# A change to a kernel

A Trainium2 kernel in raw Bass. Each change is traced through the code before it is run; then its result is given, and at the end why.

## The inputs

From the reference program:

~~~python
kernel_name = 'mk_lm_tower_d2_tok_ids256_r4_b534eb'
~~~

The reference program's inputs, by name, type and shape:

~~~text
x: int32 [16, 256]
itok_BS_0_63: int32 [16, 256]
L0_tok_move_table: float32 [250, 128]
L0_tok_pp_table: float32 [256, 32]
L0_tok_W: float32 [64, 160]
L0_tok_b: float32 [64]
L0_attn_Wk1: float32 [64, 64]
L0_attn_bk1: float32 [64]
L0_attn_Wk2: float32 [64, 64]
L0_attn_bk2: float32 [64]
L0_attn_Wq1: float32 [64, 64]
L0_attn_bq1: float32 [64]
L0_attn_Wq2: float32 [64, 64]
L0_attn_bq2: float32 [64]
L0_attn_Wv: float32 [64, 64]
L0_attn_bv: float32 [64]
L0_attn_ln_w: float32 [64]
L0_attn_ln_b: float32 [64]
L0_attn_Wo: float32 [64, 64]
L0_attn_bo: float32 [64]
L0_ffn_Wr: float32 [64, 8]
L0_ffn_br: float32 [8]
L0_ffn_ln_g: float32 [8, 64]
L0_ffn_ln_b: float32 [8, 64]
L0_ffn_W1: float32 [8, 64, 256]
L0_ffn_b1: float32 [8, 256]
L0_ffn_W2: float32 [8, 256, 64]
L0_ffn_b2: float32 [8, 64]
L1_attn_Wq: float32 [4, 64, 64]
L1_attn_Wk: float32 [4, 64, 64]
L1_attn_Wv: float32 [4, 64, 64]
L1_attn_Wo: float32 [4, 64, 64]
L1_attn_bo: float32 [4, 64]
L1_attn_ln1_g: float32 [4, 64]
L1_attn_ln1_b: float32 [4, 64]
L1_attn_W1: float32 [4, 64, 256]
L1_attn_b1: float32 [4, 256]
L1_attn_W2: float32 [4, 256, 64]
L1_attn_b2: float32 [4, 64]
L1_attn_ln2_g: float32 [4, 64]
L1_attn_ln2_b: float32 [4, 64]
L1_ffn_Wg: float32 [8, 64]
L1_ffn_bg: float32 [8]
L1_ffn_W1: float32 [8, 256, 64]
L1_ffn_b1: float32 [8, 256]
L1_ffn_W2: float32 [8, 64, 256]
L1_ffn_b2: float32 [8, 64]
~~~

## The kernel

This version passes the check below. Parts that the changes do not touch are left out, as marked.

~~~python
from contextlib import ExitStack
import concourse.bass as bass
from concourse import mybir
ALU = mybir.AluOpType
ACT = mybir.ActivationFunctionType
F32 = mybir.dt.float32
BF16 = mybir.dt.bfloat16
I32 = mybir.dt.int32
AX_X = mybir.AxisListType.X
P = 128
D = 64
S = 256
B = 16
G = 4
U = 2
GC = 512
UC = 1024
UT = 16
E = 8
HID = 256
LAYERS = 4
DH = 8
EPS = 1e-5
PHASES = 64
MAGIC = 0x5F1FFFF9
NEWTON_A, NEWTON_B = 0.703952253, 2.38924456
# ... lines 27 to 33 stand in the diff
        self.count = [0] * 8
        self.at = {}
    def add(self, key, bank):
        self.at[key] = (bank, self.count[bank])
        self.count[bank] += 1
def plan_psum():
# ... lines 40 to 65 left out
    for g in range(G):
        plan.add(("v0", g), g % 2)
        for h in range(2):
            for jb in range(2):
                plan.add(("score", g, h, jb), 2 + 2 * h + jb)
        if 1 <= g < 3:
            plan.add(("ret", g - 1), 6 + (g - 1) % 2)
    for what, g, b in (("ret", 2, 6), ("xt", 0, 0), ("xt", 1, 7), ("o0", 0, 0), ("o0", 1, 7), ("ret", 3, 1),
                       ("xt", 2, 6), ("xt", 3, 7), ("o0", 2, 0), ("o0", 3, 1)):
        plan.add(("xt", 1, g) if what == "xt" else (what, g), b)
    def prepare(m, u, banks):
# ... lines 77 to 80 left out
        for n, key in enumerate(keys):
            plan.add(key, banks[n % len(banks)])
# ... lines 83 to 92 left out
PAIRS = E // 2
STEPS = G * E
class Step:
    def __init__(self, m, u, pair, n):
        self.m, self.n, self.s, self.g = m, n, n // 2, 2 * u + n % 2
        self.ring = n % 2
        self.e = 2 * pair + self.s
        self.t = 2 * PAIRS * 4 * m + PAIRS * 4 * u + 4 * pair + n
        self.first = self.t < 2
        self.very_first = self.t == 0
# ... lines 103 to 111 stand in the diff
    def __init__(self, n):
        self.n, self.done = n, n + 1
        self.g, self.layer = n % G, n // G
        self.ring = n % 2
        self.last = self.layer == LAYERS - 1
def job_at(t, stage):
    return Job(t - stage) if 0 <= t - stage < JOBS else None
def bank_before(t, what, nth=1):
    at = [n for n, (w, _, _, k) in enumerate(BEAT) if w == what and k == nth][0]
    for back in range(1, 4 * len(BEAT)):
        ago, n = divmod(at - back, len(BEAT))
        name, stage, bank, k = BEAT[n]
        m = t + ago - stage
        if bank == BEAT[at][2] and 0 <= m < JOBS:
            return name, PER_JOB[name] * m + k
    return None, 0
class Chain:
    def __init__(self, eng, sem):
        self.eng, self.sem, self.n = eng, sem, 0
    def __call__(self, ins):
        ins.then_inc(self.sem, 1)
        self.n += 1
        return ins
    def settle(self):
        self.eng.wait_ge(self.sem, self.n)
def lm_tower(nc, a, out):
    use = plan_psum()
    ctx = ExitStack()
    with ctx:
        def sb(name, shape, dt=F32):
            return ctx.enter_context(nc.sbuf_tensor(name, shape, dt))
# ... lines 143 to 149 stand in the diff
        Cen = sb("Cen", [P, G * GC])
        Rest = sb("Rest", [P, G * GC])
        XT = sb("XT", [P, G * GC])
        mom = sb("mom", [P, G * E, 3])
        stat = sb("stat", [P, 4, G * E])
        Ph = sb("Ph", [P, G, 4 * GC])
# ... lines 156 to 158 left out
        Gk = sb("Gk", [P, 2, 2, GC])
        ff = Gk[:, :, :, :].rearrange("p a b c -> p (a b c)")[:, 0:LAYERS * (HID + P)].rearrange(
            "p (l c) -> p l c", l=LAYERS)
        Turn = Rest
        Sc = sb("Sc", [P, 2, 4, 384])
        Vt = sb("Vt", [P, G, GC])
        Hd = sb("Hd", [P, 2, 2, 2, GC])
        XE = Ph[:, 3, :]
        Acc = Rest
        w1all = Hd[0:D, :, :, :, :].rearrange("p a b c d -> p (a b c d)")[:, 0:E * HID]
        Tmp = sb("Tmp", [P, GC])
        Wb = sb("Wb", [P, 2, GC])
        Yt = Wb
        Qe = Ph[:, 0, :].rearrange("p (n c) -> p n c", n=G)
# ... lines 173 to 180 stand in the diff
        rt = sb("rt", [P, 8, UT])
        comb = sb("comb", [P, 16, 16])
        combr = sb("combr", [P, 16, 16])
        comb3 = sb("comb3", [P, 16, 3, 16], BF16)
        CT = sb("CT", [P, G * GC], BF16)
        ident = sb("ident", [P, P])
        identb = sb("identb", [P, P], BF16)
# ... lines 188 to 193 stand in the diff
        epos_i = sb("epos_i", [P, UT], I32)
        epos = sb("epos", [P, UT])
        prio_i = sb("prio_i", [P, UT * E], I32)
        prio = sb("prio", [P, UT * E])
        turn = sb("turn", [P, 8])
# ... lines 199 to 201 left out
        ppT = sb("ppT", [32, S])
# ... lines 203 to 214 left out
        rows0 = rows[:, 0:2 * D].rearrange("p (n d) -> p n d", n=2)
        bdg = sb("bdg", [P, 2, 2 * E])
        rowg = rows[:, 2 * D:2 * D + 2 * E].rearrange("p (n e) -> p n e", n=2)
        b2col = sb("b2col", [P, 2, E])
        b1all = sb("b1all", [P, 2, E, 2])
# ... lines 220 to 229 stand in the diff
        psum_full = [sem(f"psum_full{b}") for b in range(8)]
# ... lines 231 to 237 stand in the diff
        l1_means = [sem(f"l1_means{w}") for w in range(2)]
        centred = [sem(f"centred{w}") for w in range(2)]
        normed = [sem(f"normed{w}") for w in range(2)]
        w1m_in = [sem(f"w1m_in{m}") for m in range(2)]
        w2m_in = [sem(f"w2m_in{m}") for m in range(2)]
        out_done = sem("out_done")
        zeros_ready, consts_ready, ident_ready = sem("zeros_ready"), sem("consts_ready"), sem("ident_ready")
        pool_step, dve_step, act_step = sem("pool_step"), sem("dve_step"), sem("act_step")
        iota_ready, b1all_in, select_ready = sem("iota_ready"), sem("b1all_in"), sem("select_ready")
        tables_ready, onehot_ready = sem("tables_ready"), sem("onehot_ready")
        tab_lhs_ready = sem("tab_lhs_ready")
        means_ready, cen_ready, xn_ready = sem("means_ready"), sem("cen_ready"), sem("xn_ready")
        frac_ready, cs_ready, hx_ready = sem("frac_ready"), sem("cs_ready"), sem("hx_ready")
        gap_ready, tanh_ready = sem("gap_ready"), sem("tanh_ready")
        w1_scaled, comb_ready, b1_in = sem("w1_scaled"), sem("comb_ready"), sem("b1_in")
        up_made, up_read = sem("up_made"), sem("up_read")
# ... lines 254 to 259 stand in the diff
            eng.wait_ge(psum_full[b], n + 1)
        def taken(eng, key):
            b, n = use[key]
            eng.wait_ge(psum_free[b], n + 1)
        def bank_free(key):
# ... lines 265 to 267 left out
            return bank[b]
        def made(ins, key):
            ins.then_inc(psum_full[use[key][0]], 1)
        def read(ins, key):
            ins.then_inc(psum_free[use[key][0]], 1)
        def ps(key):
# ... lines 274 to 279 stand in the diff
        def l1_taken(eng, what, job):
            n = PER_JOB[what]
            eng.wait_ge(l1_read[what], n * job.n + n)
        def l1_reused(eng, what, job):
            if job.n >= 2:
                eng.wait_ge(l1_made[what], PER_JOB[what] * (job.n - 1))
# ... lines 286 to 290 left out
        def gslice(g):
            return slice(g * GC, (g + 1) * GC)
        def gsl(t, g):
            return t[:, gslice(g)]
        def usl(t, u):
            return t[:, u * UC:(u + 1) * UC].rearrange("p (t d) -> p t d", d=D)
        def tiles(t, g):
            return gsl(t, g).rearrange("p (t d) -> p t d", d=D)
        def row(ap, n=E):
            return ap.unsqueeze(1).broadcast_to([P, n, D])
        def wide(ap, n, d=D):
            return ap.unsqueeze(2).broadcast_to([P, n, d])
        @block.sync
        def _(sp):
            sp.dma_start(mtT[:, :], a["move_tableT"]).then_inc(tab_in, 16)
            sp.dma_start(tokW[:, :], a["tok_WT"][0:P, :]).then_inc(tab_in, 16)
            sp.dma_start(ppW[:, :], a["tok_WT"][P:P + 32, :]).then_inc(tab_in, 16)
            sp.dma_start(ppT[:, :], a["pp_tableT"]).then_inc(tab_in, 16)
            sp.dma_start(tokb[0:96, :], a["tok_b"].partition_broadcast(96)).then_inc(tab_in, 16)
            for g in range(G):
                sl = slice(g * UC, (g + 1) * UC)
                sp.dma_start(tok_i[:, sl], a["x"][sl].partition_broadcast(P)).then_inc(tok_in[g], 16)
                sp.dma_start(pp_i[0:96, sl], a["itok"][sl].partition_broadcast(96)).then_inc(tok_in[g], 16)
            def expert_weights(m):
                src = a[f"w1e{m}"].rearrange("e p c -> p e c")
                sp.dma_start(w1m[:, :, 0:HID + (m == 0)], src).then_inc(w1m_in[m], 16)
                sp.dma_start(w2m[:, :, :], a[f"w2e{m}"].rearrange("e p c -> p e c")).then_inc(w2m_in[m], 16)
# ... lines 318 to 329 stand in the diff
            for layer in range(LAYERS):
                sp.dma_start(ff[:, layer, HID:HID + P].rearrange("p (c d) -> p c d", c=2),
                             a["l1_W2"][layer].rearrange("(c p) d -> p c d", c=2)).then_inc(l1w_in, 16)
            sp.wait_ge(up_made, 4 * STEPS)
            sp.wait_ge(down_made, STEPS)
            expert_weights(1)
            for g in range(G):
                taken(sp, ("at", 1, g))
                for h in range(2):
                    for jb in range(2):
                        dst = out[4 * g + 2 * h + jb].rearrange("(j p) d -> p j d", p=P)
                        src = gsl(Hs, g).rearrange("p (b j k d) -> p b j k d", b=2, j=2, k=2)[:, jb, :, h, :]
                        sp.dma_start(dst, src).then_inc(out_done, 16)
            sp.wait_ge(out_done, 16 * B)
        @block.gpsimd
        def _(pool):
            step = Chain(pool, pool_step)
            gp = nc.gpsimd
            step(gp.iota(iota_i[:, :], [[0, 1]], base=0, channel_multiplier=1))
            step(gp.iota(epos_i[:, :], [[0, 4], [P, 2], [0, 2]], base=1, channel_multiplier=1))
            step(gp.iota(prio_i[:, :], [[0, UT], [-1, E]], base=E, channel_multiplier=0))
            step.settle()
            step(gp.tensor_copy(epos[:, :], epos_i[:, :]))
            step(gp.tensor_copy(prio[:, :], prio_i[:, :]))
            gp.tensor_copy(iota_f[:, 0:1], iota_i[:, :]).then_inc(iota_ready, 1)
            gp.memset(bd0[:, :, :], 0.0)
            gp.memset(bdg[:, :, :], 0.0)
            gp.memset(w_enc1[:, :, :], 0.0)
            gp.memset(w_enc2[:, :, :], 0.0)
            gp.memset(onescol[:, :], 1.0).then_inc(zeros_ready, 1)
            step(gp.memset(ident[:, :], 0.0))
            step(gp.memset(select[:, :, :], 0.0))
            step(gp.memset(headmask[:, :], 1.0))
            step(gp.memset(causal[:, :], 1.0))
            step.settle()
            gp.affine_select(out=ident[:, :], in_=ident[:, :], compare_op=ALU.not_equal, fill=1.0, base=0,
                             pattern=[[-1, P]], channel_multiplier=1).then_inc(ident_ready, 1)
            hm = headmask[:, :].rearrange("p (b c) -> p b c", c=DH)
            step(gp.affine_select(out=hm, in_=hm, compare_op=ALU.is_ge, fill=0.0, base=0,
                                  pattern=[[-DH, P // DH], [0, DH]], channel_multiplier=1))
            step.settle()
            step(gp.affine_select(out=hm, in_=hm, compare_op=ALU.is_ge, fill=0.0, base=DH - 1,
                                  pattern=[[DH, P // DH], [0, DH]], channel_multiplier=-1))
            for c in (0, 2):
# ... lines 374 to 381 stand in the diff
            gp.tensor_copy(identb[:, :], ident[:, :]).then_inc(consts_ready, 1)
            for part in range(3):
                sel = select[:, :, :].rearrange("p e (h d) -> p e h d", h=2)
                ins = gp.affine_select(out=sel, in_=sel, compare_op=ALU.not_equal, fill=1.0, base=-16 * part,
                                       pattern=[[-1, E], [-E, 2], [0, D]], channel_multiplier=1)
# ... lines 387 to 392 left out
            for u in range(U):
                pool.wait_ge(xn_ready, ln_count(0, u))
                step(gp.tensor_tensor(usl(Hs, u), usl(Hs, u), usl(Xs, u), ALU.add))
                step.settle()
                gp.tensor_tensor(usl(Hs, u), usl(Hs, u), row(rows0[:, 1, :], UT), ALU.add).then_inc(hx_ready, 1)
        @block.scalar
        def _(act):
            ac = nc.scalar
# ... lines 401 to 403 left out
            for h in range(2):
                hs = slice(h * D, (h + 1) * D)
                act.dma_start(w_enc1[hs, h, :], a["enc1"]).then_inc(enc_in, 16)
                act.dma_start(w_enc2[hs, h, :], a["enc2"][h]).then_inc(enc_in, 16)
                act.dma_start(bd0[hs, :, hs], a["Wvo"]).then_inc(enc_in, 16)
                act.dma_start(bdg[hs, :, h * E:(h + 1) * E], a["gates"]).then_inc(enc_in, 16)
# ... lines 410 to 413 left out
            act.dma_start(rows1[:, :, :, :].rearrange("p l w d -> p (l w d)"),
                          a["l1_rows"].partition_broadcast(P)).then_inc(l1_in, 16)
            for h in range(2):
                act.dma_start(b2c[h * D:(h + 1) * D, :],
                              a["l1_rows"].rearrange("(l w d) -> d l w", l=LAYERS, w=2)[:, :, 1]).then_inc(l1_in, 16)
            def xt_out(t, g):
                key = ("xt", t, g)
                full(act, key)
                if t == 0:
                    read(ac.copy(gsl(XT, g), ps(key)[:, :]), key)
                else:
                    read(ac.activation(gsl(XT, g), ps(key)[:, :], ACT.Identity, scale=v_ln0[:, 0:1],
                                       bias=v_ln0[:, 1:2]), key)
            def embed_out(g):
                full(act, ("embed", g))
                read(ac.copy(gsl(XT, g), ps(("embed", g))[:, :]), ("embed", g))
            embed_out(0)
            for g in range(G):
# ... lines 432 to 434 left out
                read(ac.copy(gsl(Hs, g), ps(("rows", g))[:, :]), ("rows", g))
                act.wait_ge(w1m_in[0], 16)
                for e in (2 * g, 2 * g + 1):
                    ac.activation(w1m[:, e, 0:HID], w1m[:, e, 0:HID], ACT.Copy,
                                  scale=w1m[:, e, HID:HID + 1]).then_inc(w1_scaled, 1)
            def gelus(u):
                for g in (2 * u, 2 * u + 1):
                    for h in range(2):
# ... lines 443 to 445 left out
                        read(ac.activation(Gk[:, g % 2, h, :], ps(("enc1", g, h))[:, :], ACT.Gelu,
                                           bias=v_b1[:, 0:1]), ("enc1", g, h))
            def tanhs(g):
                for kind in range(2):
                    for h in range(2):
# ... lines 451 to 453 left out
                        read(ac.activation(Ph[:, g, n * GC:(n + 1) * GC], ps(key)[:, :], ACT.Tanh,
# ... lines 455 to 459 left out
            tanhs(0)
            xt_out(0, 2)
            xt_out(0, 3)
            tanhs(1)
            gelus(1)
# ... lines 465 to 475 stand in the diff
            for g in range(G):
                act.wait_ge(frac_ready, g + 1)
                ac.activation(Ph[:, g, :], Ph[:, g, :], ACT.Sin, scale=TWO_PI).then_inc(cs_ready, 1)
                if g >= 2:
                    retrieved(g - 2)
# ... lines 481 to 486 left out
            def turned_out(m, g):
                key = ("xm", m, g)
                full(act, key)
                read(ac.copy(gsl(XT, g), ps(key)[:, :]), key)
            def tanh_gap(m, u):
                act.wait_ge(gap_ready, 2 * m + u + 1)
                ac.activation(rt[:, 6 + u, :], rt[:, 4 + u, :], ACT.Tanh, scale=0.5).then_inc(tanh_ready, 1)
            def operand_out(g):
                key = ("xe", 0, g)
                full(act, key)
                read(ac.copy(gsl(XE, g), ps(key)[:, :]), key)
            def weights_out(m, u):
                key = ("ct", m, u)
                full(act, key)
                read(ac.copy(CT[0:48, u * UC:(u + 1) * UC], ps(key)[0:48, :].bitcast(BF16)), key)
# ... lines 502 to 508 left out
            def experts(m):
                func = ACT.Gelu if m == 0 else ACT.Relu
                def hidden(st):
                    for k in range(4):
                        act.wait_ge(up_made, 4 * st.t + k + 1)
                        ac.activation(Hd[:, st.ring, k // 2, k % 2, :], bank[k][:, :], func,
# ... lines 515 to 518 left out
                    ac.copy(Wb[:, st.ring, :], bank[6][:, :]).then_inc(wb_read, 1)
# ... lines 520 to 536 left out
            scale = float(DH) ** -0.25
            def copy_out(what, job, dst):
                l1_full(act, what, job)
                ac.copy(dst, l1_bank(what)[:, :]).then_inc(l1_read[what], 1)
            def rows_out(what, job, n):
# ... lines 542 to 547 stand in the diff
                for jb in range(2):
                    c = slice(jb * S, (jb + 1) * S)
                    ins = ac.activation(Ke[:, g, c], l1_bank("k")[:, c], ACT.Exp, scale=scale,
# ... lines 551 to 557 stand in the diff
                for nth in range(1, 5):
                    l1_full(act, "fup", job, nth)
                    hc, h = (nth - 1) // 2, (nth - 1) % 2
                    ac.activation(Hd[:, job.ring, hc, h, :], l1_bank("fup", nth)[:, :], ACT.Gelu,
                                  bias=lvecs[:, job.layer, 4 + hc:5 + hc]).then_inc(l1_read["fup"], 1)
            def down_out(job):
                l1_reused(act, "yt", job)
                l1_full(act, "fdown", job)
                ac.activation(Yt[:, job.ring, :], l1_bank("fdown")[:, :], ACT.Identity,
                              bias=b2c[:, job.layer:job.layer + 1]).then_inc(l1_read["fdown"], 1)
            def beat(t):
                now, last, feed = job_at(t, 0), job_at(t, 1), job_at(t, 2)
                if now:
                    rows_out("xa", now, 0)
                if feed:
                    rows_out("xf", feed, 2)
                if last:
                    l1_reused(act, "o", last)
                    copy_out("qt", last, Qf[:, last.ring, :])
                if now:
                    keys_exp(now)
# ... lines 579 to 585 stand in the diff
                if feed:
                    down_out(feed)
            for t in range(BEATS):
                beat(t)
                if t == JOBS + 1:
# ... lines 591 to 596 left out
        def _(dve):
# ... lines 598 to 602 left out
            step(ve.tensor_scalar(turn[:, 1:2], iota_f[:, 0:1], 32.0, 32.0, ALU.is_ge, ALU.mult))
            step(ve.tensor_scalar(turn[:, 2:3], iota_f[:, 0:1], 64.0, 32.0, ALU.is_ge, ALU.mult))
            step.settle()
            step(ve.tensor_tensor(turn[:, 3:4], turn[:, 1:2], turn[:, 2:3], ALU.add))
            step.settle()
            step(ve.tensor_tensor(turn[:, 4:5], turn[:, 3:4], iota_f[:, 0:1], ALU.subtract))
            step.settle()
            step(ve.tensor_scalar(turn[:, 5:6], turn[:, 4:5], 0.0, 3.0e38, ALU.is_ge, ALU.mult))
            step.settle()
            step(ve.scalar_tensor_tensor(iota_f[:, 2:3], turn[:, 4:5], 1.0, turn[:, 5:6], ALU.add, ALU.add))
            dve.wait_ge(tab_in, 5 * 16)
            step(ve.tensor_scalar(mtT[:, :], mtT[:, :], 0.0, None, ALU.max))
            for part in range(3):
                step(ve.tensor_copy(ppR[:, part, 0:1], ppT[:, 0:1]))
                step(ve.tensor_tensor(ppR[:, part, 1:9], ppT[:, 31:249:31], ppT[:, 0:218:31], ALU.subtract))
                ins = ve.tensor_tensor(ppR[:, part, 9:10], ppT[:, 255:256], ppT[:, 248:249], ALU.subtract)
# ... lines 619 to 621 left out
            for n, rows in enumerate((P, 122)):
# ... lines 623 to 627 left out
                step(ve.tensor_tensor(tf[0:rows, 1, :], tf[0:rows, 0, :], tabs[0:rows, n, 0, :], ALU.subtract))
# ... lines 629 to 631 left out
                step(ve.tensor_tensor(tabs[0:rows, n, 2, :], tf[0:rows, 1, :], tabs[0:rows, n, 1, :], ALU.subtract))
# ... lines 633 to 642 left out
            step(ve.tensor_tensor(tf[0:96, 1, :], tf[0:96, 0, :], pptab[0:96, :], ALU.subtract))
# ... lines 644 to 647 left out
            ve.tensor_tensor(pptab[64:96, :], tf[64:96, 1, :], ppmid[64:96, :], ALU.subtract).then_inc(tables_ready, 1)
# ... lines 649 to 707 left out
            def layernorm(k, u, src, dst, eps=EPS):
# ... lines 709 to 711 left out
                ve.tensor_tensor(usl(Cen, u), usl(src, u), wide(mom[:, u * UT:(u + 1) * UT, 1], UT),
                                 ALU.subtract).then_inc(cen_ready, 1)
                r = inv_sqrt(u, eps)
                dve.wait_ge(cen_ready, mean_count(k, u))
                ve.tensor_tensor(usl(dst, u), usl(Cen, u), wide(r, UT), ALU.mult).then_inc(xn_ready, 1)
            def operand_norm(u):
                r = inv_sqrt_again(u)
                dve.wait_ge(xn_ready, ln_count(2, u))
                ve.tensor_tensor(usl(Xn, u), usl(Xs, u), wide(r, UT), ALU.mult).then_inc(xn_ready, 1)
# ... lines 721 to 748 left out
            for g in range(G):
# ... lines 750 to 755 left out
                ve.tensor_tensor(Ph[:, g, :], Ph[:, g, :], Turn[:, :], ALU.subtract).then_inc(frac_ready, 1)
# ... lines 757 to 812 left out
            def route_second(u):
# ... lines 814 to 817 left out
                ve.tensor_tensor(rt[:, 4 + u, :], rt[:, 0, :], rt[:, 1, :], ALU.subtract).then_inc(gap_ready, 1)
            def route_weights(m, u):
# ... lines 820 to 835 left out
                ve.tensor_tensor(comb3[:, cs, 2, :], combr[:, cs, :], comb3[:, cs, 1, :],
                                 ALU.subtract).then_inc(comb_ready, 1)
                dve.wait_ge(comb_ready, 2 * m + u + 1)
            def weigh(st):
# ... lines 840 to 846 left out
                if not st.opens:
                    ve.tensor_tensor(gsl(Acc, st.g), gsl(Acc, st.g), Tmp[:, :], ALU.add).then_inc(acc_done, 1)
                    dve.wait_ge(acc_done, st.added)
            def mixed(m, g):
                key = ("at", m, g)
                full(dve, key)
                read(ve.tensor_tensor(gsl(Hs, g), gsl(Hs, g), ps(key)[:, :], ALU.add), key)
# ... lines 854 to 860 left out
            layernorm(2, 0, Hs, Xs)
# ... lines 862 to 869 left out
            layernorm(2, 1, Hs, Xs)
# ... lines 871 to 889 left out
            layernorm(4, 0, Hs, Xs)
# ... lines 891 to 899 left out
            kstep, qstep, rstep = Chain(dve, keys_step), Chain(dve, queries_step), Chain(dve, root_step)
            def keys_max(job):
                g = job.g
                l1_full(dve, "k", job)
                kstep(ve.tensor_reduce(ksm[:, g, 0, :], l1_bank("k")[:, :].rearrange("p (b t) -> p b t", b=2),
                                       AX_X, ALU.max))
                kstep.settle()
                ve.tensor_scalar(ksm[:, g, 1, :], ksm[:, g, 0, :], -(float(DH) ** -0.25), None,
                                 ALU.mult).then_inc(negm_ready, 1)
            def keys_sum(job):
                g = job.g
                l1_taken(dve, "k", job)
                kstep(ve.reciprocal(ksm[:, g, 3, :], ksm[:, g, 2, :]))
# ... lines 913 to 926 stand in the diff
            def queries_inverse(job):
                qstep.settle()
                qstep(ve.reciprocal(small[:, job.g, 2, :], small[:, job.g, 1, :]))
            def queries_norm(job):
                qstep.settle()
                ve.tensor_tensor(heads(Qe, job.g), heads(Qe, job.g), wide(small[:, job.g, 2, :], D, DH),
# ... lines 933 to 951 stand in the diff
                    c = (job.g * E + t) * D
                    ve.bn_stats(l1mom[:, ring, w, t:t + 2, :].rearrange("p t s -> p (t s)"),
                                Xs[:, c:c + 2 * D].rearrange("p (t d) -> p d t", t=2)).then_inc(l1_means[w], 1)
            def centre(job, w, ring, nth):
                dve.wait_ge(l1_means[w], 4 * nth)
                ve.tensor_tensor(tiles(Cen, job.g), tiles(Xs, job.g), wide(l1mom[:, ring, w, :, 1], E),
                                 ALU.subtract).then_inc(centred[w], 1)
            def roots(attn, feed):
                lo = 0 if feed else E
                v, y, z, w = (l1stat[:, k, lo:2 * E] for k in range(4))
                dve.wait_ge(l1_means[1], 4 * attn.done)
                if feed:
                    dve.wait_ge(l1_means[0], 4 * feed.done)
                var = l1mom[:, attn.ring, :, :, :].rearrange("p w e s -> p (w e) s")[:, lo:2 * E, 2]
# ... lines 966 to 968 left out
            def scaled(job, w, nth):
                rstep.settle()
                dve.wait_ge(centred[w], nth)
                ve.tensor_tensor(tiles(Xn, job.g), tiles(Cen, job.g), wide(l1stat[:, 2, w * E:(w + 1) * E], E),
                                 ALU.mult).then_inc(normed[w], 1)
            def finished(g):
                l1_taken(dve, "yt", Job(JOBS - G + g))
                step(ve.tensor_tensor(gsl(Hs, g), gsl(Hs, g), gsl(Xs, g), ALU.add))
            def beat(t):
                now, attn, feed = job_at(t, 0), job_at(t, 1), job_at(t, 2)
                old = job_at(t, 3)
                if old and old.last:
# ... lines 981 to 1000 stand in the diff
                    scaled(old, 0, old.done)
                if attn:
                    scaled(attn, 1, attn.done)
                if t == JOBS:
                    step.settle()
                    layernorm(5, 0, Hs, Xn)
                if now:
# ... lines 1008 to 1021 stand in the diff
            for t in range(1, BEATS - 1):
                beat(t)
                if t == JOBS:
                    route_scores(1, 0)
                    route_best()
# ... lines 1027 to 1051 left out
        def _(pe):
            te = nc.tensor
            def col(g, j):
                return slice(g * GC + j * P, g * GC + (j + 1) * P)
            def transpose4(key, src):
                dst = bank_free(key)
                for j in range(4):
                    ins = te.transpose(dst[:, j * P:(j + 1) * P], src[:, j * P:(j + 1) * P], ident[:, :])
                made(ins, key)
            def xt(t, g, src):
                pe.wait_ge(xn_ready, ln_count(t, g // 2))
                transpose4(("xt", t, g), gsl(src, g))
            pe.wait_ge(tab_in, 5 * 16)
            pe.wait_ge(tab_lhs_ready, 1)
            for n, (lhs, rhs, rows) in enumerate(((mtT[:, 0:P], tokW, P), (mtT[:, P:250], tokW, 122),
                                                  (ppR[:, :, :], ppW, 96))):
                dst = bank_free(("table", n))
                made(te.matmul(dst[0:rows, 0:D], lhs, rhs[:, :], start=True, stop=True), ("table", n))
            def bias_through_w1():
                pe.wait_ge(b1_in, 32)
                dst = bank_free(("b1", 0))
                for e in range(E):
                    for hc in range(2):
                        c = e * HID + hc * P
                        ins = te.matmul(dst[:, 2 * e + hc:2 * e + hc + 1], w1all[:, c:c + P], blnT[:, e:e + 1],
# ... lines 1077 to 1201 left out
            def operands_in(m, u):
                keys = [("xe" if m == 0 else "xm", m, g) for g in (2 * u, 2 * u + 1)] + [("ct", m, u)]
                last = {}
# ... lines 1205 to 1209 left out
            def experts(m):
                operand = XE if m == 0 else XT
                def up(st):
                    for k in range(4):
                        hs = slice(k % 2 * D, (k % 2 + 1) * D)
                        if not st.very_first:
                            pe.wait_ge(up_read, 4 * st.t + k - 3)
                        te.matmul(bank[k][:, :], w1m[hs, st.e, k // 2 * P:(k // 2 + 1) * P],
                                  operand[hs, gslice(st.g)], start=True, stop=True).then_inc(up_made, 1)
                    if not st.very_first:
                        pe.wait_ge(wb_read, st.t)
                    te.matmul(bank[6][:, :], select[:, st.e, :], CT[:, gslice(st.g)], start=True,
                              stop=True).then_inc(wb_made, 1)
                def down(st):
# ... lines 1224 to 1226 left out
                    for hc in range(2):
                        for h in range(2):
                            ins = te.matmul(bank[4 + st.ring][h * D:(h + 1) * D, :],
                                            w2m[:, st.e, hc * D:(hc + 1) * D],
                                            Hd[:, st.ring, hc, h, :], start=(hc == 0), stop=(hc == 1))
                    ins.then_inc(down_made, 1)
                def turn_back(g):
                    last = Step(m, g // 2, PAIRS - 1, 2 + g % 2)
                    pe.wait_ge(acc_done, last.added)
                    transpose4(("at", m, g), gsl(Acc, g))
# ... lines 1237 to 1273 left out
            def l1_free(t, what, nth=1):
                name, count = bank_before(t, what, nth)
                if name is not None:
                    pe.wait_ge(l1_read[name], count)
                return l1_bank(what, nth)
            def turn(t, what, src):
                dst = l1_free(t, what)
# ... lines 1281 to 1322 stand in the diff
                    dst = l1_free(t, "fup", nth)
                    hc, h = (nth - 1) // 2, (nth - 1) % 2
                    hs = slice(h * D, (h + 1) * D)
                    te.matmul(dst[:, :], ff[hs, job.layer, hc * P:(hc + 1) * P], XT[hs, gslice(job.g)], start=True,
                              stop=True).then_inc(l1_made["fup"], 1)
            def feed_down(t, job):
                dst = l1_free(t, "fdown")
                l1_taken(pe, "fup", job)
                for hc in range(2):
                    for h in range(2):
                        ins = te.matmul(dst[h * D:(h + 1) * D, :], ff[:, job.layer, HID + hc * D:HID + (hc + 1) * D],
                                        Hd[:, job.ring, hc, h, :], start=(hc == 0), stop=(hc == 1))
                ins.then_inc(l1_made["fdown"], 1)
            def beat(t):
                now, last, feed, old = (job_at(t, stage) for stage in range(4))
                if now:
                    pe.wait_ge(normed[0], now.done)
                    turn(t, "xa", gsl(Xn, now.g))
                if feed:
                    pe.wait_ge(normed[1], feed.done)
                    turn(t, "xf", gsl(Xn, feed.g))
# ... lines 1344 to 1364 stand in the diff
                    feed_down(t, feed)
                if now:
                    context(t, now)
            pe.wait_ge(l1w_in, L1_WEIGHTS * 16)
            for t in range(BEATS):
                beat(t)
                if t == JOBS + 1:
                    pe.wait_ge(l1_read["xa"], JOBS)
                    pe.wait_ge(l1_read["kt"], JOBS)
                    pe.wait_ge(l1_read["m"], JOBS)
                    pe.wait_ge(l1_read["fup"], 4 * JOBS)
# ... lines 1376 to 1378 left out
            for what, n in PER_JOB.items():
                pe.wait_ge(l1_read[what], n * JOBS)
            turn_weights(1, 0)
            experts(1)
def kernel(**inputs):
# ... lines 1384 to 1396 left out
    arrays = {
# ... lines 1398 to 1413 left out
        "l1_attn": cat(n[l1 + "Wq"], n[l1 + "Wk"], n[l1 + "Wv"], n[l1 + "Wo"]),
        "l1_W1": n[l1 + "W1"], "l1_W2": n[l1 + "W2"],
        "l1_vecs": cat(
            cat(*[np.stack([n[l1 + v] for v in ("ln1_g", "ln1_b", "ln2_g", "ln2_b")], -1)] * 2, axis=1),
            n[l1 + "b1"].reshape(LAYERS, 2, P).transpose(0, 2, 1)).transpose(1, 0, 2),
# ... lines 1419 to 1430 left out
~~~

## The check

Each version is built for the chip and then run in the instruction-level simulator with its race detector on. The run must end, and the outputs must be finite and agree with the reference within bounds. A version can fail by a data race, a semaphore race, a deadlock, NaN or inf, wrong values, a read of memory that it has not written, or a refusal by the build. The simulator fills memory that was never written with NaN and refuses most reads of bytes that still belong to an earlier tile.

## Change 1, to the kernel above

~~~diff
--- before.py
+++ after.py
@@ -27,7 +27,7 @@
 ROUND = float(3 * 2 ** 22)
 VEC_DMAS = 3
 L1_DMAS = 4
-L1_WEIGHTS = 14
+L1_WEIGHTS = 8
 TWO_PI = 6.283185
 class PsumPlan:
     def __init__(self):
@@ -103,9 +103,10 @@
         self.opens = self.e == 0
         self.added = (PAIRS * 4 - 2) * (2 * m + u) + max(4 * pair + n - 1, 0)
 JOBS = LAYERS * G
-BEAT = (("xa", 0, 5, 1), ("xf", 2, 0, 1), ("yt", 3, 2, 1), ("m", 1, 7, 1), ("k", 0, 4, 1), ("qt", 1, 0, 1),
-        ("q", 0, 3, 1), ("o", 1, 0, 1), ("fup", 2, 1, 1), ("fup", 2, 7, 2), ("fup", 2, 6, 3), ("fup", 2, 2, 4),
-        ("v", 0, 1, 1), ("kt", 0, 7, 1), ("fdown", 2, 3, 1), ("ctx", 0, 1, 1))
+BEAT = (("xa", 0, 5, 1), ("xf", 2, 0, 1), ("yt", 3, 1, 1), ("k", 0, 5, 1), ("m", 1, 6, 1), ("qt", 1, 4, 1),
+        ("qv", 0, 0, 1), ("qv", 0, 1, 2), ("o", 1, 2, 1), ("o", 1, 3, 2),
+        ("fup", 2, 7, 1), ("fup", 2, 4, 2), ("fup", 2, 6, 3), ("fup", 2, 3, 4),
+        ("kt", 0, 6, 1), ("fdown", 2, 4, 1), ("ctx", 0, 7, 1))
 PER_JOB = {what: max(n for w, _, _, n in BEAT if w == what) for what, *_ in BEAT}
 BEATS = JOBS + 3
 class Job:
@@ -143,7 +144,8 @@
         def sem(name):
             return ctx.enter_context(nc.semaphore(name))
         ctx.enter_context(nc.allow_non_contiguous_dma("small vectors and weights, once"))
-        bank = [ctx.enter_context(nc.psum_tensor(f"bank{b}", [P, GC], F32)) for b in range(8)]
+        banks = ctx.enter_context(nc.psum_tensor("banks", [P, 8, GC], F32))
+        bank = [banks[:, b, :] for b in range(8)]
         Hs = sb("Hs", [P, G * GC])
         Xs = sb("Xs", [P, G * GC])
         Xn = sb("Xn", [P, G * GC])
@@ -173,8 +175,8 @@
         Ke = Ph[:, 1, :].rearrange("p (n c) -> p n c", n=G)
         Kt = Ph[:, 2, 0:UC].rearrange("p (n c) -> p n c", n=2)
         Qf = Ph[:, 2, UC:2 * UC].rearrange("p (n c) -> p n c", n=2)
-        Cm = sb("Cm", [P, 2, 2, P])
-        Mm = sb("Mm", [P, 2, 2, P])
+        Cm = sb("Cm", [P, 2, 2, D])
+        Mm = sb("Mm", [P, 2, 2, D])
         small = sb("small", [P, G, 3, D])
         ksm = sb("ksm", [P, G, 4, 2])
         route = sb("route", [P, 8, UT * E])
@@ -188,6 +190,7 @@
         select = sb("select", [P, E, P], BF16)
         onescol = sb("onescol", [P, 1])
         headmask = sb("headmask", [P, P])
+        mask = sb("mask", [P, D])
         causal = sb("causal", [P, 384])
         iota_i = sb("iota_i", [P, 1], I32)
         iota_f = sb("iota_f", [P, 4])
@@ -220,10 +223,10 @@
         blnT = sb("blnT", [D, E])
         w1m = sb("w1m", [P, E, HID + 4])
         w2m = sb("w2m", [P, E, P])
-        bd1 = sb("bd1", [P, LAYERS, 4, P])
+        w4 = sb("w4", [P, LAYERS, 4 * D])
         lvecs = sb("lvecs", [P, LAYERS, 6])
         b2c = sb("b2c", [P, LAYERS])
-        boB = sb("boB", [P, LAYERS, P])
+        boB = sb("boB", [P, LAYERS, D])
         l1mom = sb("l1mom", [P, 2, 2, E, 3])
         l1stat = sb("l1stat", [P, 4, 2 * E])
         rows1 = sb("rows1", [P, LAYERS, 2, D])
@@ -231,7 +234,7 @@
         psum_free = [sem(f"psum_free{b}") for b in range(8)]
         tok_in = [sem(f"tok_in{g}") for g in range(G)]
         tab_in, enc_in, vec_in, l1_in = sem("tab_in"), sem("enc_in"), sem("vec_in"), sem("l1_in")
-        l1w_in, l1_zeros, bo_ready = sem("l1w_in"), sem("l1_zeros"), sem("bo_ready")
+        l1w_in, bo_ready = sem("l1w_in"), sem("bo_ready")
         keys_step, queries_step, root_step = sem("keys_step"), sem("queries_step"), sem("root_step")
         l1_made = {what: sem(f"{what}_made") for what in PER_JOB}
         l1_read = {what: sem(f"{what}_read") for what in PER_JOB}
@@ -254,6 +257,7 @@
         wb_made, wb_read = sem("wb_made"), sem("wb_read")
         down_made, down_read, acc_done = sem("down_made"), sem("down_read"), sem("acc_done")
         negm_ready, qe_ready, qn_ready = sem("negm_ready"), sem("qe_ready"), sem("qn_ready")
+        shifted = sem("shifted")
         block = ctx.enter_context(nc.Block())
         def full(eng, key):
             b, n = use[key]
@@ -274,6 +278,9 @@
             return bank[use[key][0]]
         def l1_bank(what, nth=1):
             return bank[[b for w, _, b, k in BEAT if w == what and k == nth][0]]
+        def qv_part(w):
+            b = [b for what, _, b, k in BEAT if what == "qv" and k == 1][0]
+            return banks[:, b:b + 2, :].rearrange("p h (j w d) -> p (h j) w d", j=4, w=2)[:, :, w, :]
         def l1_full(eng, what, job, nth=None):
             n = PER_JOB[what]
             eng.wait_ge(l1_made[what], n * job.n + (nth or n))
@@ -318,12 +325,9 @@
             sp.dma_start(w1all, a["w1all"]).then_inc(b1_in, 16)
             sp.dma_start(blnT[:, :], a["blnT"]).then_inc(b1_in, 16)
             expert_weights(0)
-            sp.wait_ge(l1_zeros, 1)
-            for layer in range(LAYERS):
-                for h in range(2):
-                    hs = slice(h * D, (h + 1) * D)
-                    sp.dma_start(bd1[hs, layer, :, hs],
-                                 a["l1_attn"][layer].rearrange("d (w n) -> d w n", w=4)).then_inc(l1w_in, 16)
+            for h in range(2):
+                sp.dma_start(w4[h * D:(h + 1) * D, :, :],
+                             a["l1_attn"].rearrange("l d c -> d l c")).then_inc(l1w_in, 16)
             full(sp, ("enc2", 3, 1, 1))
             for h in range(2):
                 sp.dma_start(ff[h * D:(h + 1) * D, :, 0:HID], a["l1_W1"].rearrange("l d n -> d l n")).then_inc(l1w_in, 16)
@@ -374,8 +378,6 @@
                 tri = causal[:, c * P:(c + 1) * P]
                 step(gp.affine_select(out=tri, in_=tri, compare_op=ALU.is_ge, fill=0.0, base=0,
                                       pattern=[[1, P]], channel_multiplier=-1))
-            gp.memset(boB[:, :, :], 0.0)
-            gp.memset(bd1[:, :, :, :], 0.0).then_inc(l1_zeros, 1)
             gp.memset(comb3[:, :, :, :], 0.0)
             gp.memset(CT[:, :], 0.0)
             pool.wait_ge(ident_ready, 1)
@@ -465,11 +467,7 @@
             tanhs(2)
             tanhs(3)
             act.wait_ge(l1_in, L1_DMAS * 16)
-            act.wait_ge(l1_zeros, 1)
-            for h in range(2):
-                hs = slice(h * D, (h + 1) * D)
-                ac.activation(boB[hs, :, hs], rows1[hs, :, 0, :], ACT.Copy,
-                              scale=1.0 / (D // DH)).then_inc(bo_ready, 1)
+            ac.activation(boB[:, :, :], rows1[:, :, 0, :], ACT.Copy, scale=1.0 / (D // DH)).then_inc(bo_ready, 1)
             def retrieved(g):
                 full(act, ("ret", g))
                 read(ac.copy(gsl(Xn, g), ps(("ret", g))[:, :]), ("ret", g))
@@ -542,6 +540,9 @@
                 l1_full(act, what, job)
                 ac.activation(gsl(XT, job.g), l1_bank(what)[:, :], ACT.Identity, scale=lvecs[:, job.layer, n:n + 1],
                               bias=lvecs[:, job.layer, n + 1:n + 2]).then_inc(l1_read[what], 1)
+            def values_out(job):
+                l1_full(act, "qv", job)
+                ac.copy(Vt[:, job.g, :].rearrange("p (n d) -> p n d", d=D), qv_part(1)).then_inc(l1_read["qv"], 2)
             def keys_exp(job):
                 g = job.g
                 act.wait_ge(negm_ready, job.done)
@@ -551,7 +552,7 @@
                                         bias=ksm[:, g, 1, jb:jb + 1], accum_out=ksm[:, g, 2, jb:jb + 1])
                 ins.then_inc(l1_read["k"], 1)
             def queries_exp(job):
-                l1_taken(act, "q", job)
+                act.wait_ge(shifted, job.done)
                 ac.activation(Qe[:, job.g, :], Qe[:, job.g, :], ACT.Exp, scale=scale).then_inc(qe_ready, 1)
             def hidden_out(job):
                 l1_reused(act, "fdown", job)
@@ -579,7 +580,7 @@
                 if feed:
                     hidden_out(feed)
                 if now:
-                    copy_out("v", now, Vt[:, now.g, :])
+                    values_out(now)
                     l1_reused(act, "ctx", now)
                     copy_out("kt", now, Kt[:, now.ring, :])
                     queries_exp(now)
@@ -913,14 +914,15 @@
             def heads(t, g):
                 return t[:, g, :].rearrange("p (n d) -> p n d", d=DH)
             def queries_max(job):
-                l1_full(dve, "q", job)
-                q = l1_bank("q")[:, :].rearrange("p (n d) -> p n d", d=DH)
-                qstep(ve.tensor_reduce(small[:, job.g, 0, :], q, AX_X, ALU.max))
+                l1_full(dve, "qv", job)
+                q = qv_part(0).rearrange("p t (n d) -> p t n d", d=DH)
+                qstep(ve.tensor_reduce(small[:, job.g, 0, :].rearrange("p (t n) -> p t n", t=E), q, AX_X, ALU.max))
             def queries_shift(job):
                 qstep.settle()
-                q = l1_bank("q")[:, :].rearrange("p (n d) -> p n d", d=DH)
-                ve.tensor_tensor(heads(Qe, job.g), q, wide(small[:, job.g, 0, :], D, DH),
-                                 ALU.subtract).then_inc(l1_read["q"], 1)
+                q = qv_part(0).rearrange("p t (n d) -> p t n d", d=DH)
+                ve.tensor_tensor(Qe[:, job.g, :].rearrange("p (t n d) -> p t n d", t=E, d=DH), q,
+                                 small[:, job.g, 0, :].rearrange("p (t n) -> p t n", t=E).unsqueeze(3).broadcast_to(
+                                     [P, E, DH, DH]), ALU.subtract).then_inc(shifted, 1)
             def queries_sum(job):
                 dve.wait_ge(qe_ready, job.done)
                 qstep(ve.tensor_reduce(small[:, job.g, 1, :], heads(Qe, job.g), AX_X, ALU.add))
@@ -933,19 +935,25 @@
                                  ALU.mult).then_inc(qn_ready, 1)
             def context_out(job):
                 l1_full(dve, "ctx", job)
-                ve.tensor_tensor(Cm[:, job.ring, :, :], l1_bank("ctx")[:, 0:S].rearrange("p (b n) -> p b n", b=2),
-                                 headmask[:, :].unsqueeze(1).broadcast_to([P, 2, P]),
+                ve.tensor_tensor(Cm[:, job.ring, :, :], l1_bank("ctx")[:, 0:P].rearrange("p (b n) -> p b n", b=2),
+                                 mask[:, :].unsqueeze(1).broadcast_to([P, 2, D]),
                                  ALU.mult).then_inc(l1_read["ctx"], 1)
             def mix_out(job):
                 kstep.settle()
                 l1_full(dve, "m", job)
                 for jb in range(2):
-                    ins = ve.scalar_tensor_tensor(Mm[:, job.ring, jb, :], l1_bank("m")[:, jb * P:(jb + 1) * P],
+                    ins = ve.scalar_tensor_tensor(Mm[:, job.ring, jb, :], l1_bank("m")[:, jb * D:(jb + 1) * D],
                                                   ksm[:, job.g, 3, jb:jb + 1], boB[:, job.layer, :], ALU.mult, ALU.add)
                 ins.then_inc(l1_read["m"], 1)
-            def add_out(what, job):
-                l1_full(dve, what, job)
-                ve.tensor_tensor(gsl(Xs, job.g), gsl(Xs, job.g), l1_bank(what)[:, :], ALU.add).then_inc(l1_read[what], 1)
+            def feed_in(job):
+                l1_full(dve, "yt", job)
+                ve.tensor_tensor(gsl(Xs, job.g), gsl(Xs, job.g), l1_bank("yt")[:, :], ALU.add).then_inc(l1_read["yt"], 1)
+            def attn_in(job):
+                b = [b for what, _, b, k in BEAT if what == "o" and k == 1][0]
+                l1_full(dve, "o", job)
+                x = gsl(Xs, job.g).rearrange("p (j h e) -> p h j e", j=4, h=2)
+                ve.tensor_tensor(x, x, banks[:, b:b + 2, 0:S].rearrange("p h (j e) -> p h j e", j=4),
+                                 ALU.add).then_inc(l1_read["o"], 2)
             def measure(what, job, w, ring):
                 l1_taken(dve, what, job)
                 for t in range(0, E, 2):
@@ -981,20 +989,21 @@
                     old = None
                 if now:
                     keys_max(now)
+                if attn:
+                    mix_out(attn)
                 if old:
                     measure("yt", old, 0, old.ring)
                 if now:
                     queries_max(now)
+                if attn:
+                    attn_in(attn)
                 if old:
                     centre(old, 0, old.ring, old.done)
+                if attn:
+                    measure("o", attn, 1, attn.ring)
                 if now:
                     queries_shift(now)
                 if attn:
-                    add_out("o", attn)
-                if now:
-                    keys_sum(now)
-                if attn:
-                    measure("o", attn, 1, attn.ring)
                     roots(attn, old)
                     centre(attn, 1, attn.ring, attn.done)
                 if old:
@@ -1008,14 +1017,15 @@
                     queries_sum(now)
                     context_out(now)
                     queries_inverse(now)
+                    keys_sum(now)
                     queries_norm(now)
                 if feed:
-                    add_out("yt", feed)
+                    feed_in(feed)
                     if feed.last:
                         finished(feed.g)
-                if now:
-                    mix_out(now)
-            dve.wait_ge(bo_ready, 2)
+            step(ve.tensor_tensor(mask[:, :], headmask[:, 0:D], headmask[:, D:P], ALU.add))
+            step.settle()
+            dve.wait_ge(bo_ready, 1)
             beat(0)
             layernorm(4, 1, Hs, Xs)
             first_norms(1)
@@ -1281,42 +1291,57 @@
                 for j in range(4):
                     ins = te.transpose(dst[:, j * P:(j + 1) * P], src[:, j * P:(j + 1) * P], ident[:, :])
                 ins.then_inc(l1_made[what], 1)
-            def project(t, what, job, w):
-                dst = l1_free(t, what)
+            def queries_values(t, job):
+                for h in range(2):
+                    l1_free(t, "qv", h + 1)
+                w = w4[:, job.layer, :].rearrange("p (w n) -> p w n", w=4)
                 for j in range(4):
-                    ins = te.matmul(dst[:, j * P:(j + 1) * P], XT[:, col(job.g, j)], bd1[:, job.layer, w, :],
-                                    start=True, stop=True)
-                ins.then_inc(l1_made[what], 1)
+                    for h in range(2):
+                        hs = slice(h * D, (h + 1) * D)
+                        ins = te.matmul(l1_bank("qv", h + 1)[:, j * P:(j + 1) * P], XT[hs, col(job.g, j)],
+                                        w[hs, 0:3:2, :], start=True, stop=True)
+                ins.then_inc(l1_made["qv"], 2)
             def keys(t, job):
                 l1_taken(pe, "xa", job)
                 dst = l1_free(t, "k")
-                te.matmul(dst[:, :], bd1[:, job.layer, 1, :], gsl(XT, job.g), start=True,
-                          stop=True).then_inc(l1_made["k"], 1)
+                for h in range(2):
+                    hs = slice(h * D, (h + 1) * D)
+                    ins = te.matmul(dst[hs, :], w4[hs, job.layer, D:2 * D], XT[hs, gslice(job.g)], start=True, stop=True)
+                ins.then_inc(l1_made["k"], 1)
             def context(t, job):
                 l1_taken(pe, "kt", job)
-                l1_taken(pe, "v", job)
+                l1_taken(pe, "qv", job)
                 dst = l1_free(t, "ctx")
                 for jb in range(2):
                     for jj in range(2):
-                        c = slice((2 * jb + jj) * P, (2 * jb + jj + 1) * P)
-                        ins = te.matmul(dst[:, jb * P:(jb + 1) * P], Vt[:, job.g, c], Kt[:, job.ring, c],
-                                        start=(jj == 0), stop=(jj == 1))
+                        j = 2 * jb + jj
+                        for h in range(2):
+                            ins = te.matmul(dst[h * D:(h + 1) * D, jb * D:(jb + 1) * D],
+                                            Vt[:, job.g, (4 * h + j) * D:(4 * h + j + 1) * D],
+                                            Kt[:, job.ring, (2 * j + h) * D:(2 * j + h + 1) * D],
+                                            start=(jj == 0), stop=(jj == 1))
                 ins.then_inc(l1_made["ctx"], 1)
             def mix(t, job):
                 l1_taken(pe, "ctx", job)
                 dst = l1_free(t, "m")
                 for jb in range(2):
-                    ins = te.matmul(dst[:, jb * P:(jb + 1) * P], Cm[:, job.ring, jb, :], bd1[:, job.layer, 3, :],
-                                    start=True, stop=True)
+                    for h in range(2):
+                        hs = slice(h * D, (h + 1) * D)
+                        ins = te.matmul(dst[hs, jb * D:(jb + 1) * D], Cm[hs, job.ring, jb, :],
+                                        w4[hs, job.layer, 3 * D:4 * D], start=True, stop=True)
                 ins.then_inc(l1_made["m"], 1)
             def attend(t, job):
                 l1_taken(pe, "m", job)
                 l1_taken(pe, "qt", job)
-                dst = l1_free(t, "o")
+                for h in range(2):
+                    l1_free(t, "o", h + 1)
                 for j in range(4):
-                    ins = te.matmul(dst[:, j * P:(j + 1) * P], Qf[:, job.ring, j * P:(j + 1) * P],
-                                    Mm[:, job.ring, j // 2, :], start=True, stop=True)
-                ins.then_inc(l1_made["o"], 1)
+                    for h in range(2):
+                        hs = slice(h * D, (h + 1) * D)
+                        ins = te.matmul(l1_bank("o", h + 1)[:, j * D:(j + 1) * D],
+                                        Qf[hs, job.ring, j * P:(j + 1) * P], Mm[hs, job.ring, j // 2, :],
+                                        start=True, stop=True)
+                ins.then_inc(l1_made["o"], 2)
             def feed_up(t, job):
                 l1_taken(pe, "xf", job)
                 for nth in range(1, 5):
@@ -1344,21 +1369,23 @@
                 if old:
                     l1_taken(pe, "fdown", old)
                     turn(t, "yt", Yt[:, old.ring, :])
-                if last:
-                    mix(t, last)
                 if now:
                     keys(t, now)
                 if last:
+                    mix(t, last)
                     pe.wait_ge(qn_ready, last.done)
-                    turn(t, "qt", Qe[:, last.g, :])
+                    q = Qe[:, last.g, :].rearrange("p (h j d) -> p j h d", h=2, j=4)
+                    dst = l1_free(t, "qt")
+                    for j in range(4):
+                        ins = te.transpose(dst[:, j * P:(j + 1) * P], q[:, j, :, :], ident[:, :])
+                    ins.then_inc(l1_made["qt"], 1)
                 if now:
-                    project(t, "q", now, 0)
+                    queries_values(t, now)
                 if last:
                     attend(t, last)
                 if feed:
                     feed_up(t, feed)
                 if now:
-                    project(t, "v", now, 2)
                     l1_taken(pe, "k", now)
                     turn(t, "kt", Ke[:, now.g, :])
                 if feed:
~~~

### Trace

1. The hunks in diff order.
 - `L1_WEIGHTS` goes 14 to 8.
 - `BEAT` gets a new bank map, with `qv` on banks 0 and 1 and `o` on banks 2 and 3.
 - One PSUM tensor `banks` replaces eight.
 - `Cm`, `Mm` and `boB` narrow to D columns; `mask` is new; `w4` replaces `bd1`.
 - `l1_zeros` goes, `shifted` comes, and `qv_part` is added.
 - SP loads `w4` with two DMAs. Pool loses two memsets. ACT fills `boB` with one instruction.
 - ACT gets `values_out`, and `queries_exp` waits on `shifted`.
 - DVE changes `queries_max`, `queries_shift`, `context_out`, `mix_out`, `feed_in`, `attn_in` and its beat order, and computes `mask`.
 - PE changes `queries_values`, `keys`, `context`, `mix`, `attend`, the `qt` transpose and the beat order.

2. Weight count. `w4` brings 2 DMAs, `l1_W1` brings 2 and `l1_W2` brings 4, so 8. PE waits `L1_WEIGHTS * 16` = 128, which needs all of them. Both halves of `w4` are written in full, so removing the zero memset leaves nothing unwritten. `boB` is fully written by one ACT instruction, and `dve.wait_ge(bo_ready, 1)` matches it.

3. PSUM counts. `PER_JOB` is 2 for `qv` and `o`, and 4 for `fup`. `queries_values` ends with an increment of 2, and so does `values_out`, so job 0 gives 2, job 7 gives 16 and job 15 gives 32. `attend` and `attn_in` do the same for `o`. `l1_full` waits 2n+2, and the tail waits 2*16 = 32. These agree.

4. Layouts. `qv_part` takes bank stride 512 and j stride 128, so (h j) merges into 8 tiles. `Vt` holds tile 4h+j, and `context` reads `(4 * h + j) * D`. `Kt` holds j*128+h*64, read as `(2 * j + h) * D`. `Qe` is (h j d), and the `qt` transpose takes it to partitions (h d). `attend` puts half h in bank 2+h at j*64, and `attn_in` pairs that with `(j h e)`. The mask sums the two diagonal halves of `headmask`, giving the per-half head pattern. The bias is bo/8 over eight heads whose weights each sum to 1. Values agree.

5. Accumulation and tiles. In `context`, quadrants of h = 0 and h = 1 are disjoint. The jb=1 start clears bits only after jb=0 has finished in that quadrant. `queries_values` and `attend` send their two row halves to different banks. `keys` and `mix` send the row halves into one bank but different quadrants, where the Trainium skill's PSUM page measured collisions per bank and quadrant, though its vendor quotation on row tiles is stricter. A small doubt remains here.

6. Deadlock? In a middle beat t=6, PE makes xa, xf, yt, k, m, qt, qv, o, fup, kt, fdown, ctx. DVE takes k, m, qv, o, then later ctx. Before `queries_values`, bank 1 needs yt of job 3 read; DVE does that in `feed_in` at the end of its beat 5, needing only PE's yt of beat 6, already made. fup 4 needs bank 3, freed by `attn_in`, whose preceding `queries_max` needs only qv, already issued. kt needs fup 3, read by `hidden_out` before `values_out`. Beat 0 has no bank users from earlier beats, and beats 16 to 18 drop `now` stages. No cycle appears.

7. Reuse of banks 0 and 1 after DVE's reads. PE's `l1_free` waits only `l1_read["qv"]`, which ACT alone raises. Can PE overwrite while `queries_shift` reads? The next writer of bank 0 in beat t+1 is xf, behind `pe.wait_ge(normed[1], feed.done)`. That increment comes from `scaled(attn, 1, ...)` in DVE beat t, after `queries_shift(now)` on a strict FIFO queue. In beat 1 there is no xf, but `pe.wait_ge(qn_ready, last.done)` precedes qv and follows job 0's shift. Overwriting is ordered.

8. The two readers of banks 0 and 1 against each other. PE's last matmul raises `l1_made["qv"]` by 2. DVE then runs `l1_full(dve, "qv", job)` and reads `qv_part(0)` in `queries_max` and again in `queries_shift`. ACT runs `l1_full(act, "qv", job)` and `ac.copy(... qv_part(1))`. The w=0 and w=1 columns alternate inside the same two banks over all 128 partitions, so each bank and quadrant is touched by both engines. The bytes are disjoint, but the Trainium skill's PSUM page states that a ScalarE read with a VectorE read of one bank and quadrant collides, disjoint columns included.

9. Does an earlier ACT wait close it? For job 0 in beat 0, ACT does `rows_out` (xa), then `keys_exp`, which waits `negm_ready` ≥ 1, raised by `keys_max` before `queries_max`. `values_out` follows at once, waiting `l1_made["qv"]` ≥ 2. DVE's `queries_max` becomes ready on the same value 2. `act.wait_ge(shifted, job.done)` stands only in `queries_exp`, after `values_out` and the kt copy.

10. A middle beat, t=6. `hidden_out(feed)` waits on fup, so PE has passed `attend`, which waited for m and qt. fup 4 on bank 3 also waits for `o` to be read; `attn_in` stands after `queries_max(now)` in DVE order, so all four fup results imply `queries_max` is over. It does not imply `queries_shift(now)`, which comes after `attn_in`, `centre(old)` and `measure("o", attn)`. ACT's copy and `queries_shift` are therefore unordered even there. In the opposite direction, DVE waits for nothing raised by `values_out` before the shift. Its first such link is through `qe_ready` and ctx, later. In beat 0 neither DVE read is ordered.

11. Before the change q sat in bank 3 and v in bank 1, so the readers never met; that separation went with the merge. The k bank still has its DVE-to-ACT order through `negm_ready`.

12. Weighing. Counts, layouts, weights and bank recycling hold. The forecast fault is the unordered pair of PSUM reads in banks 0 and 1, by ACT's `values_out` and DVE's `queries_shift`, open from the first beat and in every job. It should be reported as a PSUM bank conflict under the race check before any output is compared. The remaining doubt is whether the detector counts read against read.

Verdict before the run: it fails with a data race (chance of passing: 20 in 100).

### Result

The version was refused by the build.

~~~text
AssertionError: matmul: the stationary operand (lhsT) lowers to [[8192, 128], [256, 2], [1, 64]], which must be a [K, M] pattern with exactly one free dimension (got 3 dims including the partition dim); slice or rearrange lhsT so its free dims merge (the compiler back end: "RHS AP can only have one free dimension")
  line 1455, in kernel: lm_tower(nc, aps, out)
  line 1061, in lm_tower: @block.tensor
  line 1397, in _: beat(t)
  line 1380, in beat: ins = te.transpose(dst[:, j * P:(j + 1) * P], q[:, j, :, :], ident[:, :])
~~~

## Trying a fix

The message names the `qt` transpose: its input is the stationary operand, and it lowers to `[256, 2], [1, 64]` behind the partition step 8192. `Qe` is stored as (h j d), so half h of group j starts at column 256h + 64j. `q[:, j, :, :]` joins two 64-column runs that lie 256 apart, which no single free dimension describes. The rearranged `q` set this off; step 4 checked only its values. A repair has to give each stationary operand one free dimension and still put (h d) on the partitions. Two transposes per j do that, with outputs in partitions 0-63 and 64-127. Storing `Qe` as (j h d) would also reorder `small` and add dimensions to the DVE operands. The other printed stationary operands of the attention stages have one free dimension.

~~~diff
--- before.py
+++ after.py
@@ -1375,8 +1375,10 @@
                     mix(t, last)
                     pe.wait_ge(qn_ready, last.done)
-                    q = Qe[:, last.g, :].rearrange("p (h j d) -> p j h d", h=2, j=4)
                     dst = l1_free(t, "qt")
                     for j in range(4):
-                        ins = te.transpose(dst[:, j * P:(j + 1) * P], q[:, j, :, :], ident[:, :])
+                        for h in range(2):
+                            c = (4 * h + j) * D
+                            ins = te.transpose(dst[h * D:(h + 1) * D, j * P:(j + 1) * P],
+                                               Qe[:, last.g, c:c + D], ident[:, :])
                     ins.then_inc(l1_made["qt"], 1)
                 if now:
~~~

Each input is now 64 contiguous columns, and its 64 by 128 result fills one half of the `qt` block, so `Qf` keeps the layout that `attend` reads. The last transpose still raises `qt_made` by 1. The new output offset at partition 64 matches that of `context`. The main risk is the fault hidden behind the refusal: ACT and DVE read banks 0 and 1 unordered, on disjoint bytes, and the race check may count that. Chance of passing: 62 in 100.

The patched version was refused by the build.

~~~text
DOES NOT COMPILE: (Matmult: I-4809)Source Kernel "kernel:"File "kernel.py",line 1381 [INTERNAL_ERROR] [NCC_IBIR151] PSUM partition on transpose matrix multiplication outputs must be 0, got partition 64 instead!
[cut]
~~~

### A second try, on top of the first

The first fault is gone: the operand lowers. The patch fell short because the new message demands PSUM partition 0 for the output of a transpose. For h = 1 it wrote `dst[64:128, ...]`, hence "got partition 64"; the trace is cut after that. With two pieces per j, the repair has to reach partitions 64-127 without transpose mode for h = 1. An ordinary matmul of the same 64 columns with `ident` gives `out[m, n] = Qe[n, m]`, the same values, and `context` already writes its second half there. Writing both halves at partition 0 would lose the (h d) layout that `attend` reads. The second edit mends the unordered reads of steps 8 to 10: ScalarE and VectorE read banks 0 and 1 together, which the Trainium skill's PSUM page calls a collision. `values_out` therefore waits for `shifted`, raised after both VectorE reads.

~~~diff
--- before.py
+++ after.py
@@ -543,4 +543,5 @@
             def values_out(job):
                 l1_full(act, "qv", job)
+                act.wait_ge(shifted, job.done)
                 ac.copy(Vt[:, job.g, :].rearrange("p (n d) -> p n d", d=D), qv_part(1)).then_inc(l1_read["qv"], 2)
             def keys_exp(job):
@@ -1379,6 +1380,6 @@
                         for h in range(2):
                             c = (4 * h + j) * D
-                            ins = te.transpose(dst[h * D:(h + 1) * D, j * P:(j + 1) * P],
-                                               Qe[:, last.g, c:c + D], ident[:, :])
+                            ins = te.matmul(dst[h * D:(h + 1) * D, j * P:(j + 1) * P],
+                                            Qe[:, last.g, c:c + D], ident[:, :], start=True, stop=True)
                     ins.then_inc(l1_made["qt"], 1)
                 if now:
~~~

An ordinary matmul may write at partition 64, and `qt_made` still rises by 1. The added wait cannot close a cycle: before `queries_shift`, VectorE needs only m, qv, o and the old yt, and ScalarE's share of those, the `qt` copy and `down_out`, stands earlier. Remaining risks are another refusal later in the build, the row halves that `keys` and `mix` send to one bank, and rounding in the identity product. Chance of passing: 77 in 100.

The patched version passed the check.

The run confirms that the identity matmul builds and passes; it was not run on a chip. It cures the fault and keeps the merged `qv`. The wait was not tested alone; it keeps the values copy from overlapping `queries_shift`, and in beats 0 and 1 `queries_max` as well; from beat 2 on, `hidden_out` already put the copy after `queries_max`. "ScalarE's share of those, the `qt` copy and `down_out`" omits `rows_out`, which also stands earlier. "VectorE needs only m, qv, o and the old yt" leaves out k, which `keys_max` waits for; ScalarE's share of k is `rows_out`, so no cycle follows. Storing `Qe` as (j h d) is another place to mend.

## Why change 1 failed

A stationary operand is a `[K, M]` pattern with exactly one free dimension; the rule comes from the build's message. Before the change, `turn` passed slices of 128 adjacent elements of `Qe`, which met it.

Two more rules bore on the repair. The first try broke one of them, and change 1 did not: the build's second message wants a transpose's PSUM output to start at partition 0, which the old full-width transposes did; the ordinary matmul was accepted at partition 64. Change 1 did break the other: ScalarE and VectorE must not read one bank and quadrant at once.

On a chip. The build refuses this version, so no program exists and nothing reaches a chip.

The trace in hindsight. The forecast was wrong: the build refused the version before any race check. Step 4 went wrong. It said that the `qt` transpose takes `Qe` from (h j d) to partitions (h d), and checked only which values arrive. It assumed that any view could be the transpose's input. No step tested the new PE operands for legality.

Steps 8 to 10 found a second, separate fault: ACT's `values_out` and DVE's `queries_shift` are unordered readers of banks 0 and 1, and in beats 0 and 1, which have no `hidden_out` before `values_out`, `queries_max` is too. No run tested that fault, since both refusals came from the build. The patched version does not have it: `values_out` now has `act.wait_ge(shifted, job.done)`, raised after both DVE reads. Whether the race check would have counted two reads stays open. Step 12 ranked this fault first, although a build refusal precedes any race check.

To carry over. When a change hands a matmul or transpose a rearranged view instead of a contiguous slice, write out the stationary operand's steps and counts and check that its free dims merge into one, and that a transpose's output starts at partition 0, before looking at races.
